# A change to a kernel

A Trainium2 kernel in raw Bass. Each change is traced through the code before it is run; then its result is given, and at the end why.

## The kernel

This version passes the check below. Parts that the changes do not touch are left out, as marked.

~~~python
from contextlib import ExitStack
import concourse.bass as bass
from concourse import mybir
F32 = mybir.dt.float32
F32R = mybir.dt.float32r
BF16 = mybir.dt.bfloat16
F16 = mybir.dt.float16
ALU = mybir.AluOpType
ACT = mybir.ActivationFunctionType
AX = mybir.AxisListType
P = 128
EPS = 1e-5
HEADS = 16
BANK = 512
Q_PARTS = (0, 0, 1, 1, 0, 2)
K_PARTS = (0, 1, 0, 1, 2, 0)
GROUPS = len(Q_PARTS)
PIECES = 16
MAX_ROW = 96
def order(batches, chunks):
    lag = [("Sa", 0), ("L2", 4), ("V", 2), ("Sb", 0), ("G", 4), ("Ta", 1), ("W", 2), ("C", 3), ("Tb", 1),
           ("D", 3), ("A", 2), ("M", 0), ("B", 2), ("E", 3), ("L1", 2), ("F", 3)]
    half = batches // 2
    steps = []
    for i in range(batches + 3):
        steps += [(s, i - l) for s, l in lag if 0 <= i - l < batches]
        if i == 2:
            steps.append(("X", 0))
        if 2 < i <= batches:
            at = steps.index(("F", i - 3))
            y = 3 * (i - 3)
            steps[at:at] = [("Y", n) for n in (y,) if n < PIECES]
            steps += [("Y", n) for n in (y + 1, y + 2) if n < PIECES]
        if i >= batches:
            per = -(-chunks // 3)
            steps += [("H", n) for n in range(per * (i - batches), min(per * (i - batches + 1), chunks))]
    last = batches - 1
    steps += [("I", 0), ("L2", last), ("I", 1), ("L3", 0), ("G", last), ("I", 2), ("L3", 1), ("I", 3), ("L3", 2)]
    steps += [("H", chunks)] + [("L3", half - 1)] + [("H", n) for n in range(chunks + 1, 2 * chunks)]
    for b in range(half, batches):
        steps.append(("I", b))
        if b > half:
            steps.append(("L3", b - 1))
    steps.append(("L3", last))
    return steps
def decoder_layer(nc, x, xT, ctx, ctxT, WqT, WkT, WvT, WoT, bo, W1T, b1, W2T, b2, out):
    NB, N, C = x.shape
    S = ctx.shape[1]
    FF = W1T.shape[1]
    D = C // HEADS
    CC = C // P
    FC = FF // P
    SP_ = 125
    SC = S // SP_
    HPC = P // D
    HB = NB // 2
    HN = HB * N
    CR = 4
    QUADS = HEADS // 4
    assert CC * P == C and SC * SP_ == S and HN <= BANK and 4 * N <= BANK and GROUPS * D == MAX_ROW
    ORDER = order(NB, FC)
    with ExitStack() as ctx_:
        def sb(name, shape, dt=F32):
            return ctx_.enter_context(nc.sbuf_tensor(name, shape, dt))
        def sem(name):
            return ctx_.enter_context(nc.semaphore(name))
        x_sb = sb("x_sb", [N, NB, C])
        wo = sb("wo", [P, CC, C])
        w1 = sb("w1", [P, CC * FF]); w2 = sb("w2", [P, FC * C])
# ... lines 70 to 72 left out
        wsum = sb("wsum", [P, 2]); thr = sb("thr", [P, 6])
# ... lines 74 to 77 left out
        ones = sb("ones", [P, P]); identf = sb("identf", [P, P])
# ... lines 79 to 83 left out
        mT = sb("mT", [2 * HEADS, 2, N], BF16)
# ... lines 85 to 89 left out
        with ExitStack() as early:
            def sbe(name, shape, dt=F32):
                return early.enter_context(nc.sbuf_tensor(name, shape, dt))
# ... lines 93 to 97 left out
        x1 = sb("x1", [N, 3, C]); x1T = sb("x1T", [P, 2, CC, N])
        pv = sb("pv", [P, 2, 4 * N])
        px = sb("px", [N, 2, S]); pxT = sb("pxT", [SP_, 2, SC, N])
        x2 = sb("x2", [N, NB, C])
        x2h = sb("x2h", [P, CC, NB * N], F16); x2l = sb("x2l", [P, CC, NB * N], F16)
# ... lines 103 to 108 left out
        with ExitStack() as attention:
            qs = attention.enter_context(nc.sbuf_tensor("qs", [P, HEADS, NB * N], BF16))
            ks = attention.enter_context(nc.sbuf_tensor("ks", [P, HEADS, NB * N], BF16))
        hh = sb("hh", [P, FC, HN], F32R); hl = sb("hl", [P, FC, HN], F32R)
        parts = nc.dram_tensor("parts", (2, 2, 3, HEADS * D, HN), BF16, kind="Internal").ap()
        banks = ctx_.enter_context(nc.psum_tensor("banks", [P, 8, BANK], F32))
        bank_s = [0, 1]
        bank_t = [2, 3]
        bank_v = 4
        bank_tp = 5
        bank_mm = [6, 7]
        in_qk = sem("in_qk"); in_xT = [sem("in_xT0"), sem("in_xT1")]; in_wv = sem("in_wv")
        in_ffn = sem("in_ffn"); in_x = sem("in_x"); in_wo = sem("in_wo")
# ... lines 122 to 132 left out
        xb_done = sem("xb_done")
        s_done = sem("s_done"); max_done = sem("max_done"); mcat_step = sem("mcat_step")
        mcat_done = sem("mcat_done"); m_turned = sem("m_turned"); m_placed = [sem("m_placed0"), sem("m_placed1")]
        t_done = sem("t_done"); exp_done = sem("exp_done"); pv_done = sem("pv_done"); pv_kept = sem("pv_kept")
        rden_done = sem("rden_done")
        turned = sem("turned")
        tp_free = sem("tp_free")
        mm_done = sem("mm_done")
        x2h_done = sem("x2h_done")
        y_done = sem("y_done"); bn_done = sem("bn_done"); var_done = sem("var_done")
# ... lines 143 to 146 left out
        stored = [sem("stored0"), sem("stored1")]
        block = ctx_.enter_context(nc.Block())
        TURNS = [st for st in ORDER if st[0] in "MWXACEG"]
        RESULTS = [st for st in ORDER if st[0] in "BDFI"]
        SUMS = [st for st in ORDER if st[0] in "BFI"]
        ENDS = [st for st in ORDER if st[0] in ("L1", "L2", "L3")]
        SUM_OF = {"L1": "B", "L2": "F", "L3": "I"}
        END_OF = {s: l for l, s in SUM_OF.items()}
        def count(uses, stage, b):
            return uses.index((stage, b)) + 1
        def bank_of(stage, b):
            return (count(RESULTS, stage, b) - 1) % 2
        def piece(n):
            width = 2 * CC * FF // PIECES
            n %= PIECES // 2
            return slice(n * width, (n + 1) * width)
        def quads(stage):
            return range(QUADS // 2) if stage[1] == "a" else range(QUADS // 2, QUADS)
        def cols(b):
            return slice(b * N, (b + 1) * N)
        @block.sync
        def _(sp):
            sp.dma_start(wq[:, :, :], WqT.rearrange("(c p) n -> p c n", p=P)).then_inc(in_qk, 16)
            xv = xT.rearrange("(c p) n -> p c n", p=P)
            sp.dma_start(xT_sb[:, :, 0:HN], xv[:, :, 0:HN]).then_inc(in_xT[0], 16)
            sp.dma_start(wk[:, :, :], WkT.rearrange("(c p) n -> p c n", p=P)).then_inc(in_qk, 16)
            sp.dma_start(xT_sb[:, :, HN:2 * HN], xv[:, :, HN:2 * HN]).then_inc(in_xT[1], 16)
            sp.dma_start(wv[:, :, :], WvT.rearrange("(c p) n -> p c n", p=P)).then_inc(in_wv, 16)
            sp.wait_ge(sel_done, 3)
            for b in range(NB):
                sp.dma_start(ks[MAX_ROW:P, :, cols(b)], sel[:, :, :]).then_inc(sel_placed, 16)
            def stack(half):
                cs = slice(half * HN, (half + 1) * HN)
                for side in range(2):
                    for r, made in enumerate((part1_done, part2_done, part3_done)):
                        sp.wait_ge(made, CC * (2 * half + side + 1))
                        sp.dma_start(parts[half, side, r].rearrange("(c p) n -> p c n", p=P),
                                     qk[r][:, side, :, cs]).then_inc(parted[half][side], 16)
                for side, (dst, rows) in enumerate(((qs, Q_PARTS), (ks, K_PARTS))):
                    sp.wait_ge(parted[half][side], 16 * 3)
                    for g in range(GROUPS):
                        sp.dma_start(dst[g * D:(g + 1) * D, :, cs],
                                     parts[half, side, rows[g]].rearrange("(h d) n -> d h n", d=D)
                                     ).then_inc(stacked[half], 16)
            stack(0)
            sp.dma_start(x_sb[:, :, :], x.rearrange("b n c -> n b c")).then_inc(in_x, 16)
            sp.dma_start(bo_bc[:, :], bo.partition_broadcast(N)).then_inc(in_x, 16)
            sp.dma_start(b2_bc[:, :], b2.partition_broadcast(N)).then_inc(in_x, 16)
            sp.dma_start(b1_sb[:, :], b1).then_inc(in_b1, 16)
            stack(1)
            sp.dma_start(w1[:, :].rearrange("p (c f) -> p c f", c=CC),
                         W1T.rearrange("(c p) f -> p c f", p=P)).then_inc(in_ffn, 16)
            sp.dma_start(w2[:, :].rearrange("p (c n) -> p c n", c=FC),
                         W2T.rearrange("(c p) n -> p c n", p=P)).then_inc(in_ffn, 16)
            sp.dma_start(wo[:, :, :], WoT.rearrange("(c p) n -> p c n", p=P)).then_inc(in_wo, 16)
            def load_context(b):
                if b >= CR:
                    sp.wait_ge(mm_done, count(RESULTS, "F", b - CR))
                sp.dma_start(ctxT_sb[:, :, b % CR, :],
                             ctxT[b].rearrange("(c p) s -> p c s", p=P)).then_inc(in_ctxT[b], 16)
                sp.dma_start(ctx_sb[:, :, b % CR, :],
                             ctx[b].rearrange("(c p) n -> p c n", p=SP_)).then_inc(in_ctx[b], 16)
            for stage, b in ORDER:
                if stage == "M":
                    sp.wait_ge(tp_free, count(TURNS, "M", b))
                    sp.dma_start(qs[MAX_ROW:P, :, cols(b)],
                                 mT[:, b % 2, :].unsqueeze(1).broadcast_to((2 * HEADS, HEADS, N))).then_inc(m_placed[b % 2], 16)
                if stage == "Sa":
                    load_context(b)
                if stage == "L3":
                    sp.wait_ge(ln_done, count(ENDS, "L3", b))
                    sp.dma_start(out[b], o_sb[:, b % 2, :]).then_inc(stored[b % 2], 16)
            for k in range(2):
                sp.wait_ge(stored[k], 16 * HB)
        @block.gpsimd
        def _(pool):
            pool.memset(half_neg[:, :], -0.5).then_inc(const_ready, 1)
            pool.memset(ones[:, :], 1.0).then_inc(const_ready, 1)
            pool.memset(identf[:, :], 0.0).then_inc(const_step, 1)
            pool.memset(identb[:, :], 0.0).then_inc(const_step, 1)
# ... lines 227 to 272 left out
        def _(act):
            pieces = [(half, side, c) for half in range(2) for side in range(2) for c in range(CC)]
            def part2(n):
                half, side, c = pieces[n]
                act.wait_ge(rest_done, n + 1)
                act.activation(qk[1][:, side, c, half * HN:(half + 1) * HN], rest[:, n % 2, :],
                               ACT.Copy).then_inc(part2_done, 1)
            for n, (half, side, c) in enumerate(pieces):
                act.wait_ge(proj_done, n + 1)
                act.activation(qk[0][:, side, c, half * HN:(half + 1) * HN], banks[:, n % 4, 0:HN],
                               ACT.Copy).then_inc(part1_done, 1)
                if n:
                    part2(n - 1)
            part2(len(pieces) - 1)
            act.wait_ge(const_ready, 5)
            for b in range(NB):
                act.wait_ge(v_done, b + 1)
                act.activation(v_sb[:, b, :, 0:D],
                               banks[0:N, 4 + b % 4, 0:C].rearrange("n (h d) -> n h d", d=D),
                               ACT.Copy).then_inc(v_kept, 1)
            for stage, b in ORDER:
                if stage in ("Sa", "Sb") and b == 0:
                    act.wait_ge(in_ffn, 32)
                    k, w = (0, w1) if stage == "Sa" else (1, w2)
                    if k:
                        act.wait_ge(wsum_done, 1)
                    act.activation(wtmp[:, :], w[:, :], ACT.Abs,
                                   accum_out=wsum[:, k:k + 1]).then_inc(wsum_done, 1)
                if stage in ("Ta", "Tb"):
                    for q in quads(stage):
                        n = QUADS * b + q
                        act.wait_ge(t_done, n + 1)
                        if b >= 2:
                            act.wait_ge(pv_done, b - 1)
                        act.activation(pT[:, b % 2, 4 * q:4 * q + 4, :],
                                       banks[0:N, bank_t[n % 2], 0:4 * N].rearrange("k (h n) -> k h n", n=N),
                                       ACT.Exp, scale=float(D) ** -0.5).then_inc(exp_done, 1)
                if stage == "V":
                    act.wait_ge(pv_done, b + 1)
                    if b == 0:
                        act.wait_ge(stacked[1], 16 * GROUPS * 2)
                    if b >= 2:
                        act.wait_ge(turned, count(TURNS, "W", b - 2))
                    act.activation(pv[:, b % 2, :], banks[:, bank_v, 0:4 * N], ACT.Copy).then_inc(pv_kept, 1)
                if stage in ("A", "C"):
                    use = count(TURNS, stage, b)
                    act.wait_ge(turned, use)
                    if b >= 2:
                        act.wait_ge(mm_done, count(RESULTS, "B" if stage == "A" else "D", b - 2))
                    act.activation((aT if stage == "A" else x1T)[:, b % 2, :, :],
                                   banks[:, bank_tp, 0:CC * N].rearrange("p (c n) -> p c n", n=N),
                                   ACT.Copy).then_inc(tp_free, 1)
                if stage == "D":
                    act.wait_ge(nmax_done, b + 1)
                    if b >= 2:
                        act.wait_ge(turned, count(TURNS, "E", b - 2))
                        act.wait_ge(rdx_done, b - 1)
                    act.activation(px[:, b % 2, :], banks[0:N, bank_mm[bank_of("D", b)], 0:S], ACT.Exp,
                                   bias=nmax[:, b % 2:b % 2 + 1],
                                   accum_out=den[:, b % 2:b % 2 + 1]).then_inc(px_done, 1)
                if stage == "E":
                    act.wait_ge(turned, count(TURNS, "E", b))
                    if b >= 2:
                        act.wait_ge(mm_done, count(RESULTS, "F", b - 2))
                    act.activation(pxT[:, b % 2, :, :],
                                   banks[0:SP_, bank_tp, 0:SC * N].rearrange("p (c n) -> p c n", n=N),
                                   ACT.Copy).then_inc(tp_free, 1)
                if stage == "G":
                    act.wait_ge(turned, count(TURNS, "G", b))
                    act.activation(x2h[:, :, cols(b)],
                                   banks[:, bank_tp, 0:CC * N].rearrange("p (c n) -> p c n", n=N),
                                   ACT.Copy).then_inc(x2h_done, 1)
                if stage == "H":
                    if b == 0:
# ... lines 347 to 350 left out
                    act.activation(h[:, b % 2, :], banks[:, bank_s[b % 2], 0:HN], ACT.Gelu,
                                   bias=b1_sb[:, b % FC:b % FC + 1]).then_inc(gelu_done, 1)
        @block.vector
        def _(dve):
            pieces = [(half, side, c) for half in range(2) for side in range(2) for c in range(CC)]
            def part3(n):
                half, side, c = pieces[n]
                cs = slice(half * HN, (half + 1) * HN)
                dve.wait_ge(part2_done, n + 1)
                dve.tensor_tensor(qk[2][:, side, c, cs], rest[:, n % 2, :], qk[1][:, side, c, cs],
                                  ALU.subtract).then_inc(part3_done, 1)
# ... lines 362 to 371 left out
            sums = 0
            def statistics(k):
                dve.wait_ge(y_done, sums)
                dve.bn_stats(stats[:, k, :], y[:, k, :]).then_inc(bn_done, 1)
                dve.wait_ge(bn_done, sums)
                dve.bn_aggr(mv[:, k, :], stats[:, k, :]).then_inc(var_done, 1)
            for stage, b in ORDER:
                if stage == "X":
                    dve.wait_ge(turned, count(TURNS, "X", 0))
                    dve.tensor_scalar(thr[:, 4:6], banks[:, bank_tp, 0:2], 1.0 / (C * FF), 1e-8,
                                      ALU.mult, ALU.max).then_inc(tp_free, 1)
                    dve.wait_ge(tp_free, count(TURNS, "X", 0))
                    dve.tensor_scalar(thr[:, 0:2], thr[:, 4:6], 0.5, None, ALU.mult).then_inc(thr_done, 1)
                    dve.tensor_scalar(thr[:, 2:4], thr[:, 4:6], -0.5, None, ALU.mult).then_inc(thr_done, 1)
                if stage in ("Sa", "Sb"):
                    if b >= 2:
# ... lines 388 to 394 left out
                if stage == "Sb":
                    dve.wait_ge(max_done, QUADS * (b + 1))
                    dve.tensor_copy(mcat[:, b % 2, 0:HEADS], mx[:, b % 2, :]).then_inc(mcat_step, 1)
                    dve.wait_ge(mcat_step, b + 1)
                    dve.tensor_tensor(mcat[:, b % 2, HEADS:2 * HEADS], mx[:, b % 2, :],
                                      mcat[:, b % 2, 0:HEADS], ALU.subtract).then_inc(mcat_done, 1)
                if stage == "M":
                    dve.wait_ge(turned, count(TURNS, "M", b))
                    if b >= 2:
                        dve.wait_ge(m_placed[b % 2], 16 * (b // 2))
                    dve.tensor_copy(mT[:, b % 2, :],
                                    banks[0:2 * HEADS, bank_tp, 0:N // 2].bitcast(BF16)).then_inc(tp_free, 1)
                if stage == "W":
                    av = banks[0:N, bank_tp, :].rearrange("n (h e) -> n h e", e=32)
                    dve.wait_ge(turned, count(TURNS, "W", b))
                    if b >= 2:
                        dve.wait_ge(tp_free, count(TURNS, "W", b - 2))
                    dve.reciprocal(rden[:, b % 2, :], av[:, :, D]).then_inc(rden_done, 1)
                    if b >= 2:
                        dve.wait_ge(turned, count(TURNS, "A", b - 2))
                    dve.wait_ge(rden_done, b + 1)
                    dve.tensor_tensor(a_sb[:, b % 2, :].rearrange("n (h d) -> n h d", d=D), av[:, :, 0:D],
                                      rden[:, b % 2, :].unsqueeze(2).broadcast_to((N, HEADS, D)),
                                      ALU.mult).then_inc(tp_free, 1)
                if stage == "D":
                    dve.wait_ge(mm_done, count(RESULTS, "D", b))
                    if b >= 2:
                        dve.wait_ge(px_done, b - 1)
                    dve.tensor_reduce(nmax[:, b % 2:b % 2 + 1], banks[0:N, bank_mm[bank_of("D", b)], 0:S],
                                      AX.X, ALU.max, negate=True).then_inc(nmax_done, 1)
                if stage == "E":
                    dve.wait_ge(px_done, b + 1)
# ... lines 427 to 449 left out
                if stage in ("L1", "L2", "L3"):
# ... lines 451 to 463 left out
                    dve.tensor_scalar(to, y[:, k, :], mv[:, k, 0:1], rstd[:, k, 1:2], ALU.subtract,
                                      ALU.mult).then_inc(ln_done, 1)
                if stage == "G":
                    dve.wait_ge(x2h_done, b + 1)
                    dve.tensor_tensor(x2l[:, :, cols(b)],
                                      banks[:, bank_tp, 0:CC * N].rearrange("p (c n) -> p c n", n=N),
                                      x2h[:, :, cols(b)], ALU.subtract).then_inc(tp_free, 1)
                if stage == "H":
                    f = b % FC
                    if b == FC:
                        dve.wait_ge(mm_done, count(RESULTS, "I", HB - 1))
                    dve.wait_ge(gelu_done, b + 1)
                    dve.tensor_copy(hh[:, f, :], h[:, b % 2, :]).then_inc(hh_done, 1)
                    dve.wait_ge(hh_done, b + 1)
                    dve.tensor_tensor(hl[:, f, :], h[:, b % 2, :], hh[:, f, :].bitcast(F32),
                                      ALU.subtract).then_inc(hl_done, 1)
        @block.tensor
        def _(pe):
# ... lines 482 to 496 left out
            for b in range(NB):
                if b >= 4:
                    pe.wait_ge(v_kept, b - 3)
                for c in range(CC):
                    mm = pe.matmul(banks[0:N, 4 + b % 4, 0:C], xT_sb[:, c, cols(b)], wv[:, c, :],
                                   start=(c == 0), stop=(c == CC - 1))
                mm.then_inc(v_done, 1)
            def bank_tp_ready(stage, b):
                use = count(TURNS, stage, b)
                if use > 1:
                    pe.wait_ge(tp_free, use - 1)
            def bank_mm_ready(stage, b):
                use = count(RESULTS, stage, b)
                if use > 2:
                    last, lb = RESULTS[use - 3]
                    if last == "D":
                        pe.wait_ge(px_done, lb + 1)
                    else:
                        pe.wait_ge(y_done, count(SUMS, last, lb))
                return banks[0:N, bank_mm[(use - 1) % 2], :]
            def turn(src, rows, parts):
                for c in range(parts):
                    w = src.shape[1] // parts
                    mm = pe.transpose(banks[0:w, bank_tp, c * rows:(c + 1) * rows],
                                      src[:, c * w:(c + 1) * w], identf[0:rows, 0:rows])
                mm.then_inc(turned, 1)
            pe.wait_ge(v_kept, NB)
            pe.wait_ge(rest_done, 8)
            pe.wait_ge(const_ready, 5)
            for stage, b in ORDER:
                if stage == "X":
                    pe.wait_ge(wsum_done, 2)
                    bank_tp_ready("X", 0)
                    pe.matmul(banks[:, bank_tp, 0:2], ones[:, :], wsum[:, 0:2],
                              start=True, stop=True).then_inc(turned, 1)
                if stage in ("Sa", "Sb"):
                    if stage == "Sa" and b % HB == 0:
                        pe.wait_ge(stacked[b // HB], 16 * GROUPS * 2)
                    for q in quads(stage):
                        n = QUADS * b + q
                        if n >= 2:
                            pe.wait_ge(max_done, n - 1)
                        for j in range(4):
                            mm = pe.matmul(banks[0:N, bank_s[n % 2], j * N:(j + 1) * N],
                                           qs[0:MAX_ROW, 4 * q + j, cols(b)], ks[0:MAX_ROW, 4 * q + j, cols(b)],
                                           start=True, stop=True)
                        mm.then_inc(s_done, 1)
                if stage == "M":
                    pe.wait_ge(mcat_done, b + 1)
                    bank_tp_ready("M", b)
                    pe.transpose(banks[0:2 * HEADS, bank_tp, 0:N // 2].bitcast(BF16), mcat[:, b % 2, :],
                                 identb[0:N, 0:N]).then_inc(turned, 1)
                if stage in ("Ta", "Tb"):
                    if b == 0:
                        pe.wait_ge(sel_placed, 16 * NB)
                    pe.wait_ge(m_placed[b % 2], 16 * (b // 2 + 1))
                    for q in quads(stage):
                        n = QUADS * b + q
                        if n >= 2:
                            pe.wait_ge(exp_done, n - 1)
                        for j in range(4):
                            mm = pe.matmul(banks[0:N, bank_t[n % 2], j * N:(j + 1) * N],
                                           ks[:, 4 * q + j, cols(b)],
                                           qs[:, 4 * q + j, cols(b)], start=True, stop=True)
                        mm.then_inc(t_done, 1)
                if stage == "V":
                    pe.wait_ge(exp_done, QUADS * (b + 1))
                    if b:
                        pe.wait_ge(pv_kept, b)
                    for hd in range(HEADS):
                        r, j = hd // 4, hd % 4
                        mm = pe.matmul(banks[32 * j:32 * j + 32, bank_v, r * N:(r + 1) * N],
                                       v_sb[:, b, hd, :], pT[:, b % 2, hd, :], start=True, stop=True)
                    mm.then_inc(pv_done, 1)
                if stage == "W":
                    pe.wait_ge(pv_kept, b + 1)
                    bank_tp_ready("W", b)
                    for r in range(HEADS // 4):
                        mm = pe.transpose(banks[0:N, bank_tp, r * P:(r + 1) * P],
                                          pv[:, b % 2, r * N:(r + 1) * N], identf[:, :])
                    mm.then_inc(turned, 1)
                if stage == "A":
                    pe.wait_ge(tp_free, count(TURNS, "W", b))
                    bank_tp_ready("A", b)
                    turn(a_sb[:, b % 2, :], N, CC)
                if stage == "B":
                    pe.wait_ge(tp_free, count(TURNS, "A", b))
                    if b == 0:
                        pe.wait_ge(in_wo, 16)
                    to = bank_mm_ready("B", b)
                    for c in range(CC):
                        mm = pe.matmul(to[:, 0:C], aT[:, b % 2, c, :], wo[:, c, :],
                                       start=(c == 0), stop=(c == CC - 1))
                    mm.then_inc(mm_done, 1)
                if stage == "C":
                    pe.wait_ge(ln_done, count(ENDS, "L1", b))
                    bank_tp_ready("C", b)
                    turn(x1[:, b % 3, :], N, CC)
                if stage == "D":
                    pe.wait_ge(tp_free, count(TURNS, "C", b))
                    pe.wait_ge(in_ctxT[b], 16)
                    to = bank_mm_ready("D", b)
                    for c in range(CC):
                        mm = pe.matmul(to[:, 0:S], x1T[:, b % 2, c, :], ctxT_sb[:, c, b % CR, :],
                                       start=(c == 0), stop=(c == CC - 1))
                    mm.then_inc(mm_done, 1)
                if stage == "E":
                    pe.wait_ge(px_done, b + 1)
                    bank_tp_ready("E", b)
                    turn(px[:, b % 2, :], N, SC)
                if stage == "F":
                    pe.wait_ge(tp_free, count(TURNS, "E", b))
                    pe.wait_ge(in_ctx[b], 16)
                    to = bank_mm_ready("F", b)
                    for c in range(SC):
                        mm = pe.matmul(to[:, 0:C], pxT[:, b % 2, c, :], ctx_sb[:, c, b % CR, :],
                                       start=(c == 0), stop=(c == SC - 1))
                    mm.then_inc(mm_done, 1)
                if stage == "G":
                    pe.wait_ge(ln_done, count(ENDS, "L2", b))
                    bank_tp_ready("G", b)
                    turn(x2[:, b, :], N, CC)
                if stage == "H":
                    half, f = b // FC, b % FC
                    if b == 0:
                        pe.wait_ge(max_done, QUADS * NB)
                        pe.wait_ge(tern_done, PIECES // 2)
                    pe.wait_ge(tp_free, count(TURNS, "G", HB * (half + 1) - 1))
                    if b >= 2:
                        pe.wait_ge(gelu_done, b - 1)
                    mms = [(c, part) for c in range(CC) for part in (x2h, x2l)]
                    for i, (c, part) in enumerate(mms):
                        mm = pe.matmul(banks[:, bank_s[b % 2], 0:HN], t1[:, c, f * P:(f + 1) * P],
                                       part[:, c, half * HN:(half + 1) * HN],
                                       start=(i == 0), stop=(i == len(mms) - 1))
                    mm.then_inc(hid_done, 1)
                if stage == "I":
                    to = bank_mm_ready("I", b)
# ... lines 635 to 644 left out
def kernel(**inputs):
# ... lines 646 to 649 left out
    def turned(m):
        return np.ascontiguousarray(np.moveaxis(m, -1, -2))
# ... lines 652 to 664 left out
    args = [nc.dram_tensor(k, v.shape, mybir.dt.from_np(v.dtype), kind="ExternalInput").ap()
            for k, v in arrays.items()]
    args.append(nc.dram_tensor("out", x.shape, F32, kind="ExternalOutput").ap())
# ... lines 668 to 671 left out
~~~

## The check

Each version is built for the chip and then run in the instruction-level simulator with its race detector on. The run must end, and the outputs must be finite and agree with the reference within bounds. A version can fail by a data race, a semaphore race, a deadlock, NaN or inf, wrong values, a read of memory that it has not written, or a refusal by the build. The simulator fills memory that was never written with NaN and refuses most reads of bytes that still belong to an earlier tile. The race detector takes semaphore waits and drains, with what follows from them, as order. Queue order serves between TensorE's matmuls and transposes, except in the row-tile case below; on another engine it does not order a compute instruction's write after an earlier compute instruction's read, whatever the distance. It also counts as data races, when nothing orders them, two engines on one PSUM bank and 32-partition quadrant, reads included; two matmuls from different row tiles of one tiling mode into one bank and quadrant; and two Pool instructions in which different Q7 cores both read or both write the same 16 partitions, the cores being counted from each operand's start partition. A wait on an engine's compute instruction covers its earlier compute instructions. Most reads of SBUF or PSUM bytes last written under another tensor's name are refused, padding included.

## Change 1, to the kernel above

~~~diff
--- before.py
+++ after.py
@@ -18,24 +18,25 @@
 PIECES = 16
 MAX_ROW = 96
 def order(batches, chunks):
-    lag = [("Sa", 0), ("L2", 4), ("V", 2), ("Sb", 0), ("G", 4), ("Ta", 1), ("W", 2), ("C", 3), ("Tb", 1),
-           ("D", 3), ("A", 2), ("M", 0), ("B", 2), ("E", 3), ("L1", 2), ("F", 3)]
-    half = batches // 2
+    lag = [("Sa", 0), ("L1", 3), ("M", 1), ("F", 4), ("V", 2), ("L2", 4), ("Ta", 1), ("W", 2), ("C", 3),
+           ("Tb", 1), ("G", 4), ("D", 3), ("A", 2), ("Sb", 0), ("B", 2), ("E", 3)]
+    half, last = batches // 2, batches - 1
     steps = []
+    y = h = 0
     for i in range(batches + 3):
-        steps += [(s, i - l) for s, l in lag if 0 <= i - l < batches]
-        if i == 2:
+        for s, l in lag:
+            if 0 <= i - l < batches:
+                steps.append((s, i - l))
+            if i > 3 and (s, l) in (("L2", 4), ("E", 3)):
+                steps += [("Y", k) for k in range(y, min(y + 2, PIECES))]
+                y = min(y + 2, PIECES)
+        if i == 3:
             steps.append(("X", 0))
-        if 2 < i <= batches:
-            at = steps.index(("F", i - 3))
-            y = 3 * (i - 3)
-            steps[at:at] = [("Y", n) for n in (y,) if n < PIECES]
-            steps += [("Y", n) for n in (y + 1, y + 2) if n < PIECES]
-        if i >= batches:
-            per = -(-chunks // 3)
-            steps += [("H", n) for n in range(per * (i - batches), min(per * (i - batches + 1), chunks))]
-    last = batches - 1
-    steps += [("I", 0), ("L2", last), ("I", 1), ("L3", 0), ("G", last), ("I", 2), ("L3", 1), ("I", 3), ("L3", 2)]
+        if i >= batches - 1:
+            steps += [("H", k) for k in range(h, min(h + 2, chunks))]
+            h = min(h + 2, chunks)
+    steps += [("F", last), ("I", 0), ("L2", last), ("I", 1), ("L3", 0), ("G", last), ("I", 2), ("L3", 1),
+              ("I", 3), ("L3", 2)]
     steps += [("H", chunks)] + [("L3", half - 1)] + [("H", n) for n in range(chunks + 1, 2 * chunks)]
     for b in range(half, batches):
         steps.append(("I", b))
@@ -114,8 +115,7 @@
         banks = ctx_.enter_context(nc.psum_tensor("banks", [P, 8, BANK], F32))
         bank_s = [0, 1]
         bank_t = [2, 3]
-        bank_v = 4
-        bank_tp = 5
+        bank_tp = [4, 5]
         bank_mm = [6, 7]
         in_qk = sem("in_qk"); in_xT = [sem("in_xT0"), sem("in_xT1")]; in_wv = sem("in_wv")
         in_ffn = sem("in_ffn"); in_x = sem("in_x"); in_wo = sem("in_wo")
@@ -133,10 +133,10 @@
         xb_done = sem("xb_done")
         s_done = sem("s_done"); max_done = sem("max_done"); mcat_step = sem("mcat_step")
         mcat_done = sem("mcat_done"); m_turned = sem("m_turned"); m_placed = [sem("m_placed0"), sem("m_placed1")]
-        t_done = sem("t_done"); exp_done = sem("exp_done"); pv_done = sem("pv_done"); pv_kept = sem("pv_kept")
+        t_done = sem("t_done"); exp_done = sem("exp_done"); pv_kept = sem("pv_kept")
         rden_done = sem("rden_done")
         turned = sem("turned")
-        tp_free = sem("tp_free")
+        tp_free = [sem("tp_free0"), sem("tp_free1")]
         mm_done = sem("mm_done")
         x2h_done = sem("x2h_done")
         y_done = sem("y_done"); bn_done = sem("bn_done"); var_done = sem("var_done")
@@ -147,19 +147,26 @@
         stored = [sem("stored0"), sem("stored1")]
         block = ctx_.enter_context(nc.Block())
         TURNS = [st for st in ORDER if st[0] in "MWXACEG"]
-        RESULTS = [st for st in ORDER if st[0] in "BDFI"]
+        RESULTS = [st for st in ORDER if st[0] in "VBDFI"]
         SUMS = [st for st in ORDER if st[0] in "BFI"]
         ENDS = [st for st in ORDER if st[0] in ("L1", "L2", "L3")]
         SUM_OF = {"L1": "B", "L2": "F", "L3": "I"}
         END_OF = {s: l for l, s in SUM_OF.items()}
         def count(uses, stage, b):
             return uses.index((stage, b)) + 1
+        def tp_of(stage, b):
+            return banks[:, bank_tp[(count(TURNS, stage, b) - 1) % 2], :]
         def bank_of(stage, b):
             return (count(RESULTS, stage, b) - 1) % 2
         def piece(n):
             width = 2 * CC * FF // PIECES
             n %= PIECES // 2
             return slice(n * width, (n + 1) * width)
+        def tp_read(eng, stage, b):
+            use = count(TURNS, stage, b)
+            eng.wait_ge(tp_free[(use - 1) % 2], (use + 1) // 2)
+        def tp_freed(stage, b):
+            return tp_free[(count(TURNS, stage, b) - 1) % 2]
         def quads(stage):
             return range(QUADS // 2) if stage[1] == "a" else range(QUADS // 2, QUADS)
         def cols(b):
@@ -189,15 +196,11 @@
                                      parts[half, side, rows[g]].rearrange("(h d) n -> d h n", d=D)
                                      ).then_inc(stacked[half], 16)
             stack(0)
+            stack(1)
             sp.dma_start(x_sb[:, :, :], x.rearrange("b n c -> n b c")).then_inc(in_x, 16)
             sp.dma_start(bo_bc[:, :], bo.partition_broadcast(N)).then_inc(in_x, 16)
             sp.dma_start(b2_bc[:, :], b2.partition_broadcast(N)).then_inc(in_x, 16)
             sp.dma_start(b1_sb[:, :], b1).then_inc(in_b1, 16)
-            stack(1)
-            sp.dma_start(w1[:, :].rearrange("p (c f) -> p c f", c=CC),
-                         W1T.rearrange("(c p) f -> p c f", p=P)).then_inc(in_ffn, 16)
-            sp.dma_start(w2[:, :].rearrange("p (c n) -> p c n", c=FC),
-                         W2T.rearrange("(c p) n -> p c n", p=P)).then_inc(in_ffn, 16)
             sp.dma_start(wo[:, :, :], WoT.rearrange("(c p) n -> p c n", p=P)).then_inc(in_wo, 16)
             def load_context(b):
                 if b >= CR:
@@ -207,12 +210,13 @@
                 sp.dma_start(ctx_sb[:, :, b % CR, :],
                              ctx[b].rearrange("(c p) n -> p c n", p=SP_)).then_inc(in_ctx[b], 16)
             for stage, b in ORDER:
-                if stage == "M":
-                    sp.wait_ge(tp_free, count(TURNS, "M", b))
-                    sp.dma_start(qs[MAX_ROW:P, :, cols(b)],
-                                 mT[:, b % 2, :].unsqueeze(1).broadcast_to((2 * HEADS, HEADS, N))).then_inc(m_placed[b % 2], 16)
                 if stage == "Sa":
                     load_context(b)
+                if stage == "Sa" and b == 1:
+                    sp.dma_start(w1[:, :].rearrange("p (c f) -> p c f", c=CC),
+                                 W1T.rearrange("(c p) f -> p c f", p=P)).then_inc(in_ffn, 16)
+                    sp.dma_start(w2[:, :].rearrange("p (c n) -> p c n", c=FC),
+                                 W2T.rearrange("(c p) n -> p c n", p=P)).then_inc(in_ffn, 16)
                 if stage == "L3":
                     sp.wait_ge(ln_done, count(ENDS, "L3", b))
                     sp.dma_start(out[b], o_sb[:, b % 2, :]).then_inc(stored[b % 2], 16)
@@ -291,37 +295,41 @@
                                banks[0:N, 4 + b % 4, 0:C].rearrange("n (h d) -> n h d", d=D),
                                ACT.Copy).then_inc(v_kept, 1)
             for stage, b in ORDER:
-                if stage in ("Sa", "Sb") and b == 0:
+                if stage in ("Sa", "Sb") and b == 2:
                     act.wait_ge(in_ffn, 32)
                     k, w = (0, w1) if stage == "Sa" else (1, w2)
                     if k:
                         act.wait_ge(wsum_done, 1)
                     act.activation(wtmp[:, :], w[:, :], ACT.Abs,
                                    accum_out=wsum[:, k:k + 1]).then_inc(wsum_done, 1)
+                if stage == "M":
+                    tp_read(act, "M", b)
+                    act.dma_start(qs[MAX_ROW:P, :, cols(b)],
+                                 mT[:, b % 2, :].unsqueeze(1).broadcast_to((2 * HEADS, HEADS, N))).then_inc(m_placed[b % 2], 16)
                 if stage in ("Ta", "Tb"):
                     for q in quads(stage):
                         n = QUADS * b + q
                         act.wait_ge(t_done, n + 1)
                         if b >= 2:
-                            act.wait_ge(pv_done, b - 1)
+                            act.wait_ge(mm_done, count(RESULTS, "V", b - 2))
                         act.activation(pT[:, b % 2, 4 * q:4 * q + 4, :],
                                        banks[0:N, bank_t[n % 2], 0:4 * N].rearrange("k (h n) -> k h n", n=N),
                                        ACT.Exp, scale=float(D) ** -0.5).then_inc(exp_done, 1)
                 if stage == "V":
-                    act.wait_ge(pv_done, b + 1)
+                    act.wait_ge(mm_done, count(RESULTS, "V", b))
                     if b == 0:
                         act.wait_ge(stacked[1], 16 * GROUPS * 2)
                     if b >= 2:
                         act.wait_ge(turned, count(TURNS, "W", b - 2))
-                    act.activation(pv[:, b % 2, :], banks[:, bank_v, 0:4 * N], ACT.Copy).then_inc(pv_kept, 1)
+                    act.activation(pv[:, b % 2, :], banks[:, bank_mm[bank_of("V", b)], 0:4 * N], ACT.Copy).then_inc(pv_kept, 1)
                 if stage in ("A", "C"):
                     use = count(TURNS, stage, b)
                     act.wait_ge(turned, use)
                     if b >= 2:
                         act.wait_ge(mm_done, count(RESULTS, "B" if stage == "A" else "D", b - 2))
                     act.activation((aT if stage == "A" else x1T)[:, b % 2, :, :],
-                                   banks[:, bank_tp, 0:CC * N].rearrange("p (c n) -> p c n", n=N),
-                                   ACT.Copy).then_inc(tp_free, 1)
+                                   tp_of(stage, b)[:, 0:CC * N].rearrange("p (c n) -> p c n", n=N),
+                                   ACT.Copy).then_inc(tp_freed(stage, b), 1)
                 if stage == "D":
                     act.wait_ge(nmax_done, b + 1)
                     if b >= 2:
@@ -335,12 +343,12 @@
                     if b >= 2:
                         act.wait_ge(mm_done, count(RESULTS, "F", b - 2))
                     act.activation(pxT[:, b % 2, :, :],
-                                   banks[0:SP_, bank_tp, 0:SC * N].rearrange("p (c n) -> p c n", n=N),
-                                   ACT.Copy).then_inc(tp_free, 1)
+                                   tp_of(stage, b)[0:SP_, 0:SC * N].rearrange("p (c n) -> p c n", n=N),
+                                   ACT.Copy).then_inc(tp_freed(stage, b), 1)
                 if stage == "G":
                     act.wait_ge(turned, count(TURNS, "G", b))
                     act.activation(x2h[:, :, cols(b)],
-                                   banks[:, bank_tp, 0:CC * N].rearrange("p (c n) -> p c n", n=N),
+                                   tp_of(stage, b)[:, 0:CC * N].rearrange("p (c n) -> p c n", n=N),
                                    ACT.Copy).then_inc(x2h_done, 1)
                 if stage == "H":
                     if b == 0:
@@ -378,9 +386,9 @@
             for stage, b in ORDER:
                 if stage == "X":
                     dve.wait_ge(turned, count(TURNS, "X", 0))
-                    dve.tensor_scalar(thr[:, 4:6], banks[:, bank_tp, 0:2], 1.0 / (C * FF), 1e-8,
-                                      ALU.mult, ALU.max).then_inc(tp_free, 1)
-                    dve.wait_ge(tp_free, count(TURNS, "X", 0))
+                    dve.tensor_scalar(thr[:, 4:6], tp_of(stage, b)[:, 0:2], 1.0 / (C * FF), 1e-8,
+                                      ALU.mult, ALU.max).then_inc(tp_freed(stage, b), 1)
+                    tp_read(dve, "X", 0)
                     dve.tensor_scalar(thr[:, 0:2], thr[:, 4:6], 0.5, None, ALU.mult).then_inc(thr_done, 1)
                     dve.tensor_scalar(thr[:, 2:4], thr[:, 4:6], -0.5, None, ALU.mult).then_inc(thr_done, 1)
                 if stage in ("Sa", "Sb"):
@@ -403,19 +411,19 @@
                     if b >= 2:
                         dve.wait_ge(m_placed[b % 2], 16 * (b // 2))
                     dve.tensor_copy(mT[:, b % 2, :],
-                                    banks[0:2 * HEADS, bank_tp, 0:N // 2].bitcast(BF16)).then_inc(tp_free, 1)
+                                    tp_of(stage, b)[0:2 * HEADS, 0:N // 2].bitcast(BF16)).then_inc(tp_freed(stage, b), 1)
                 if stage == "W":
-                    av = banks[0:N, bank_tp, :].rearrange("n (h e) -> n h e", e=32)
+                    av = tp_of(stage, b)[0:N, :].rearrange("n (h e) -> n h e", e=32)
                     dve.wait_ge(turned, count(TURNS, "W", b))
                     if b >= 2:
-                        dve.wait_ge(tp_free, count(TURNS, "W", b - 2))
+                        tp_read(dve, "W", b - 2)
                     dve.reciprocal(rden[:, b % 2, :], av[:, :, D]).then_inc(rden_done, 1)
                     if b >= 2:
                         dve.wait_ge(turned, count(TURNS, "A", b - 2))
                     dve.wait_ge(rden_done, b + 1)
                     dve.tensor_tensor(a_sb[:, b % 2, :].rearrange("n (h d) -> n h d", d=D), av[:, :, 0:D],
                                       rden[:, b % 2, :].unsqueeze(2).broadcast_to((N, HEADS, D)),
-                                      ALU.mult).then_inc(tp_free, 1)
+                                      ALU.mult).then_inc(tp_freed(stage, b), 1)
                 if stage == "D":
                     dve.wait_ge(mm_done, count(RESULTS, "D", b))
                     if b >= 2:
@@ -466,8 +474,8 @@
                 if stage == "G":
                     dve.wait_ge(x2h_done, b + 1)
                     dve.tensor_tensor(x2l[:, :, cols(b)],
-                                      banks[:, bank_tp, 0:CC * N].rearrange("p (c n) -> p c n", n=N),
-                                      x2h[:, :, cols(b)], ALU.subtract).then_inc(tp_free, 1)
+                                      tp_of(stage, b)[:, 0:CC * N].rearrange("p (c n) -> p c n", n=N),
+                                      x2h[:, :, cols(b)], ALU.subtract).then_inc(tp_freed(stage, b), 1)
                 if stage == "H":
                     f = b % FC
                     if b == FC:
@@ -503,21 +511,23 @@
                 mm.then_inc(v_done, 1)
             def bank_tp_ready(stage, b):
                 use = count(TURNS, stage, b)
-                if use > 1:
-                    pe.wait_ge(tp_free, use - 1)
+                if use > 2:
+                    pe.wait_ge(tp_free[(use - 1) % 2], (use - 1) // 2)
             def bank_mm_ready(stage, b):
                 use = count(RESULTS, stage, b)
                 if use > 2:
                     last, lb = RESULTS[use - 3]
                     if last == "D":
                         pe.wait_ge(px_done, lb + 1)
+                    elif last == "V":
+                        pe.wait_ge(pv_kept, lb + 1)
                     else:
                         pe.wait_ge(y_done, count(SUMS, last, lb))
                 return banks[0:N, bank_mm[(use - 1) % 2], :]
-            def turn(src, rows, parts):
+            def turn(to, src, rows, parts):
                 for c in range(parts):
                     w = src.shape[1] // parts
-                    mm = pe.transpose(banks[0:w, bank_tp, c * rows:(c + 1) * rows],
+                    mm = pe.transpose(to[0:w, c * rows:(c + 1) * rows],
                                       src[:, c * w:(c + 1) * w], identf[0:rows, 0:rows])
                 mm.then_inc(turned, 1)
             pe.wait_ge(v_kept, NB)
@@ -527,7 +537,7 @@
                 if stage == "X":
                     pe.wait_ge(wsum_done, 2)
                     bank_tp_ready("X", 0)
-                    pe.matmul(banks[:, bank_tp, 0:2], ones[:, :], wsum[:, 0:2],
+                    pe.matmul(tp_of(stage, b)[:, 0:2], ones[:, :], wsum[:, 0:2],
                               start=True, stop=True).then_inc(turned, 1)
                 if stage in ("Sa", "Sb"):
                     if stage == "Sa" and b % HB == 0:
@@ -544,7 +554,7 @@
                 if stage == "M":
                     pe.wait_ge(mcat_done, b + 1)
                     bank_tp_ready("M", b)
-                    pe.transpose(banks[0:2 * HEADS, bank_tp, 0:N // 2].bitcast(BF16), mcat[:, b % 2, :],
+                    pe.transpose(tp_of(stage, b)[0:2 * HEADS, 0:N // 2].bitcast(BF16), mcat[:, b % 2, :],
                                  identb[0:N, 0:N]).then_inc(turned, 1)
                 if stage in ("Ta", "Tb"):
                     if b == 0:
@@ -561,26 +571,25 @@
                         mm.then_inc(t_done, 1)
                 if stage == "V":
                     pe.wait_ge(exp_done, QUADS * (b + 1))
-                    if b:
-                        pe.wait_ge(pv_kept, b)
+                    bank_mm_ready("V", b)
                     for hd in range(HEADS):
                         r, j = hd // 4, hd % 4
-                        mm = pe.matmul(banks[32 * j:32 * j + 32, bank_v, r * N:(r + 1) * N],
+                        mm = pe.matmul(banks[32 * j:32 * j + 32, bank_mm[bank_of("V", b)], r * N:(r + 1) * N],
                                        v_sb[:, b, hd, :], pT[:, b % 2, hd, :], start=True, stop=True)
-                    mm.then_inc(pv_done, 1)
+                    mm.then_inc(mm_done, 1)
                 if stage == "W":
                     pe.wait_ge(pv_kept, b + 1)
                     bank_tp_ready("W", b)
                     for r in range(HEADS // 4):
-                        mm = pe.transpose(banks[0:N, bank_tp, r * P:(r + 1) * P],
+                        mm = pe.transpose(tp_of(stage, b)[0:N, r * P:(r + 1) * P],
                                           pv[:, b % 2, r * N:(r + 1) * N], identf[:, :])
                     mm.then_inc(turned, 1)
                 if stage == "A":
-                    pe.wait_ge(tp_free, count(TURNS, "W", b))
+                    tp_read(pe, "W", b)
                     bank_tp_ready("A", b)
-                    turn(a_sb[:, b % 2, :], N, CC)
+                    turn(tp_of(stage, b), a_sb[:, b % 2, :], N, CC)
                 if stage == "B":
-                    pe.wait_ge(tp_free, count(TURNS, "A", b))
+                    tp_read(pe, "A", b)
                     if b == 0:
                         pe.wait_ge(in_wo, 16)
                     to = bank_mm_ready("B", b)
@@ -591,9 +600,9 @@
                 if stage == "C":
                     pe.wait_ge(ln_done, count(ENDS, "L1", b))
                     bank_tp_ready("C", b)
-                    turn(x1[:, b % 3, :], N, CC)
+                    turn(tp_of(stage, b), x1[:, b % 3, :], N, CC)
                 if stage == "D":
-                    pe.wait_ge(tp_free, count(TURNS, "C", b))
+                    tp_read(pe, "C", b)
                     pe.wait_ge(in_ctxT[b], 16)
                     to = bank_mm_ready("D", b)
                     for c in range(CC):
@@ -603,9 +612,9 @@
                 if stage == "E":
                     pe.wait_ge(px_done, b + 1)
                     bank_tp_ready("E", b)
-                    turn(px[:, b % 2, :], N, SC)
+                    turn(tp_of(stage, b), px[:, b % 2, :], N, SC)
                 if stage == "F":
-                    pe.wait_ge(tp_free, count(TURNS, "E", b))
+                    tp_read(pe, "E", b)
                     pe.wait_ge(in_ctx[b], 16)
                     to = bank_mm_ready("F", b)
                     for c in range(SC):
@@ -615,13 +624,13 @@
                 if stage == "G":
                     pe.wait_ge(ln_done, count(ENDS, "L2", b))
                     bank_tp_ready("G", b)
-                    turn(x2[:, b, :], N, CC)
+                    turn(tp_of(stage, b), x2[:, b, :], N, CC)
                 if stage == "H":
                     half, f = b // FC, b % FC
                     if b == 0:
                         pe.wait_ge(max_done, QUADS * NB)
                         pe.wait_ge(tern_done, PIECES // 2)
-                    pe.wait_ge(tp_free, count(TURNS, "G", HB * (half + 1) - 1))
+                    tp_read(pe, "G", HB * (half + 1) - 1)
                     if b >= 2:
                         pe.wait_ge(gelu_done, b - 1)
                     mms = [(c, part) for c in range(CC) for part in (x2h, x2l)]
~~~

### Trace

1. Hunks in order.
- `order`: new lags (L1 3, M 1, F 4), Y after L2 and E from i=4, X at the end of i=3, H in pairs from `i >= batches - 1`, `("F", last)` moved to the tail.
- Banks: `bank_tp = [4, 5]`; `bank_v` goes.
- Semaphores: `pv_done` goes; `tp_free` becomes two.
- V joins RESULTS; helpers `tp_of`, `tp_read`, `tp_freed` are added.
- SP: `stack(1)` moves ahead of x, bo, b2, b1; w1/w2 load at Sa 1; the M DMA leaves.
- ACT: weight sums move to b==2; the M DMA arrives; V waits on `mm_done` and reads `bank_mm`.
- ACT, DVE and PE reads and writes of the turning bank go through `tp_of`, with `tp_freed` and `tp_read`.
- PE: `bank_tp_ready` works at distance two; V writes `bank_mm` after `bank_mm_ready`.

2. Sizes. `GROUPS * D == MAX_ROW` gives D=16, so C=256 and CC=2. The tail lists I 0..3 before `L3(half - 1)`, so half=4 and NB=8. The input shapes are not printed; N=100 and FC=8 fit the bounds (HN=400) and are assumed. H now gets two chunks at each of i=7, 8, 9, 10, which is 0..7 and complete for FC=8.

3. Does the new order keep producers before consumers? For i=7: Sa7, L1(4), M6, F3, V5, L2(3), Y, Ta6, W5, C4, Tb6, G3, D4, A5, Sb7, B5, E4, Y, then H0, H1. For i=8: L1(5), M7, F4, V6, L2(4), Ta7, W6, C5, Tb7 and so on. Every batch has M before Ta, Ta/Tb before V, V before W, W before A, A before B, B before L1, L1 before C, and E before F in the next trip. At the tail F7, I0, L2(7), I1, L3(0), G7. i=10 gives L1(7) and E7. The chain holds.

4. Turning banks. Use u goes to bank (u-1)%2 and waits `tp_free[(use - 1) % 2]` at `(use - 1) // 2`. Use 3 waits tp_free[0]>=1, use 4 tp_free[1]>=1, use 5 tp_free[0]>=2: exactly the previous users of that bank. `tp_read` waits (use+1)//2, its own use included. Use u+2 cannot start before use u is freed, so increments from ACT and DVE on one semaphore never overlap. G is freed by DVE only after `x2h_done`, so ACT's read is over. Closed by `bank_tp_ready`.

5. V in banks 6 and 7. First RESULTS entries: V0, B0, V1, D0, B1. Use 3 (V1) waits for V0 via `pv_kept` 1; D0 (use 4) waits for B0 through `y_done`. B is summed in left-out DVE lines, which appear to be what raises `y_done`. The earlier v projection in banks 4..7 is cleared by `pe.wait_ge(v_kept, NB)`. ACT's V read waits on `mm_done` at V's own count. No conflict here.

6. Can SP or ACT block? `load_context(b)` at Sa(b) waits F(b-4), which now sits later in the same trip i=b. F(b-4) needs E(b-4) and in_ctx(b-4), both earlier, and nothing that SP issues afterwards, since the M DMA is on ACT. w1/w2 are issued at Sa 1, before the first such wait at b=4. ACT's `tp_read(act, "M", b)` needs DVE's M copy, which needs PE's transpose and `mcat_done` from Sb of the previous trip. No cycle.

7. mT and mcat reuse. DVE M(b) waits `m_placed[b % 2]` at 16*(b//2): for b=2 that is 16, the placement of batch 0. Sb(b) overwrites mcat[b%2] after DVE's M(b-2) already waited `turned`. x1 has three slots: L1(b) at i=b+3 follows F(b-3) at i=b+1. X and Y: wsum from Sa 2/Sb 2, X at i=3, Y0..7 by i=5, so `tern_done` 8 is reachable at H0.

8. H now begins at i=7. Is the memory it writes free? `qs` and `ks` are entered in `with ExitStack() as attention:`, which closes right before `hh = sb("hh", ...)` and `hl`. qs holds 16 x 800 x 2 = 25600 bytes a partition. hh and hl hold 8 x 400 x 4 = 12800 each, together exactly 25600. So hh lies on qs heads 0..7 and hl on heads 8..15, with allocation resuming where the closed stack began. One hh chunk is 1600 bytes; one qs head is 800 x 2 = 1600 bytes. hh[:, 0, :] is thus qs head 0 for every batch, and hl[:, 0, :] is head 8.

9. Last reader of qs: PE in Ta/Tb of batch 7, `qs[:, 4 * q + j, cols(b)]`, at i=8. Previously H began at i=8 after Tb7 in that trip, so the `hid_done`/`gelu_done` chain put every T matmul before the first hh write. Now H0 and H1 stand at i=7. What guards H0? PE waits `max_done` 32 (all scores), `tern_done` 8 and G(3); none mentions `t_done` of batch 7. The ACT lines at `b == 0` in H are left out, but ACT reaches H0 before its own Ta7, so a wait there for batch 7's exponentials could only hang.

10. Is it merely an unordered pair? DVE at H0: wait gelu_done 1, `tensor_copy(hh[:, 0, :])`, wait hh_done, write `hl[:, 0, :]`; the same for H1. Later in its own order DVE reaches M7 and increments `tp_freed("M", 7)`. A wait on that covers DVE's earlier instructions. ACT's `tp_read(act, "M", 7)` precedes the DMA, and PE's Ta7 waits `m_placed[1]` at 64. So the hh and hl writes come before Ta7 on every schedule: an ordered overwrite, not a race. On the other side, T6 and Sb7 precede H0 on PE, and the wait chain through `hid_done` and `gelu_done` covers them.

11. Consequence. Ta7, q=0, j=0 reads qs[0:128, 0, 700:800]. Rows 96..127 were rewritten by the M7 DMA under the name qs. Rows 0..95 were last written under hh. That is a read of another tensor's bytes, refused. Heads 1, 8 and 9 suffer likewise. The M7 DMA would also damage rows 96..127 of hh for I. Were the read allowed, batch 7's scores would be wrong.

12. Remaining: `act.dma_start` is a plain same-dtype copy, legal on that queue. Moving x, bo and b1 only delays loads that their semaphores guard. No new space is taken.

13. Weighing: banks and semaphores hold, and the fault is the aliasing of hh/hl with qs, met at Ta7 on every schedule. It rests on the printed allocation order and NB=8. The forecast is a refused read of bytes that hh now owns; wrong values would be next.

Verdict before the run: it reads memory that it has not written, or goes out of bounds (chance of passing: 5 in 100).

### Result

The version read memory that it had not written, or went out of bounds.

~~~text
RuntimeError: Attempt to read data for sbuf tensor qs (id: 59) accessed memory that's potentially conflicting with
  - hh (line 65, 
~~~

## Trying a fix

Steps 8 to 11 found this: the message's `qs` is Ta7's operand, `hh` its overwriter; the message is cut after "line 65,". The repair must put every H after Tb7, so H starts at `i >= batches` with enough chunks per trip.

~~~diff
--- before.py
+++ after.py
@@ -33,7 +33,8 @@
         if i == 3:
             steps.append(("X", 0))
-        if i >= batches - 1:
-            steps += [("H", k) for k in range(h, min(h + 2, chunks))]
-            h = min(h + 2, chunks)
+        if i >= batches:
+            per = -(-chunks // 3)
+            steps += [("H", k) for k in range(h, min(h + per, chunks))]
+            h = min(h + per, chunks)
     steps += [("F", last), ("I", 0), ("L2", last), ("I", 1), ("L3", 0), ("G", last), ("I", 2), ("L3", 1),
               ("I", 3), ("L3", 2)]
~~~

H0 now follows Tb7 in trip 8, so PE order with `hid_done` and `gelu_done` puts the last `qs` read before the first `hh` write. Three trips hold all first-half chunks: 3, 3 and 2 for eight. Two per trip would lose two. Bank and semaphore counts come from uses that exclude H, so they stay. The risk is a second fault in left-out lines, hidden until now; the printed waits show none. Chance of passing: 83 in 100.

The patched version passed the check.

The run confirms that starting `H` at `i >= batches` is enough; the patched version was not run on a chip. The message of the failed run does not name the refused reader; that it is Ta7 follows from the order in steps 9 to 11. The patch cures the fault, since the hidden values now land after the last `qs` read. ACT's wait on `hid_done` rests on lines left out. It gives up H0 and H1 in trip 7. Separate bytes for `hh` and `hl` would also remove the overlap, if there is room for them, so putting every H after Tb7 need not be the only repair; this was not run, and the space totals are not printed.

## Why change 1 failed

The check's statement gives the rule: most reads of SBUF or PSUM bytes last written under another tensor's name are refused. Before the change, `if i >= batches` kept H behind Tb7. By the code a chip would be harmed (not run): batch 7 would multiply hidden values as queries, and its M DMA would overwrite rows 96..127 of live `hh`.

The trace in hindsight. The forecast was right: a refused read. Steps 9 to 11 decided it and hold. Step 8's overlap is confirmed by the message for `hh` and `qs`. N=100 and FC=8 are assumed there; the chunk-to-head equality holds for any N, but placing `hl` on heads 8..15 needs FC=8 and stays unconfirmed. Step 5 rests on left-out DVE lines for `y_done`. The patched version keeps the two-bank turning and V in `bank_mm`, so steps 4 to 6 agree with its pass.

To carry over. When a schedule change moves a stage earlier, or a use of an older buffer later, check whether the stage's output buffer was allocated after the older buffer's stack closed. Then find the last read or write of the older buffer in the new order and what makes the first write wait for it.
